# A change to a kernel

A Trainium2 kernel in Tile. Each change is traced through the code before it is run; then its result is given, and at the end why.

## The inputs

The reference program's inputs, by name, type and shape:

~~~text
x: float32 [128, 128, 256]
adj: float32 [128, 128, 128]
L0_gnn_w_se: float32 [3, 256]
L0_gnn_b_se: float32 [3]
L0_gnn_conv1_w: float32 [256, 256, 1]
L0_gnn_bn1_g: float32 [256]
L0_gnn_bn1_b: float32 [256]
L0_gnn_bn1_m: float32 [256]
L0_gnn_bn1_v: float32 [256]
L0_gnn_conv2_w: float32 [256, 256, 17]
L0_gnn_bn2_g: float32 [256]
L0_gnn_bn2_b: float32 [256]
L0_gnn_bn2_m: float32 [256]
L0_gnn_bn2_v: float32 [256]
L0_gnn_w_msg: float32 [256, 256]
L0_gnn_b_msg: float32 [256]
L0_gnn_w_ih: float32 [768, 512]
L0_gnn_b_ih: float32 [768]
L0_gnn_w_hh: float32 [768, 256]
L0_gnn_b_hh: float32 [768]
L1_gnn_W1: float32 [5, 256, 512]
L1_gnn_b1: float32 [5, 512]
L1_gnn_W2: float32 [5, 512, 256]
L1_gnn_b2: float32 [5, 256]
L1_gnn_fusion_w: float32 [5]
~~~

## The kernel

This version passes the check below.

~~~python
from contextlib import ExitStack
import concourse.bass as bass
import concourse.tile as tile
from concourse import mybir
from concourse.masks import make_identity
from concourse._compat import with_exitstack
F32 = mybir.dt.float32
AF = mybir.ActivationFunctionType
ALU = mybir.AluOpType
AX = mybir.AxisListType
P = 128
EPS = 1e-5
KW = 17
PAD = 8
BB = 4
HG = 64
OUTW = 64
LW = 80
NP_ = LW // 2
WCH = 64
NR = 2 * LW - P
PARTS = [32, 32, 32, 16, 16]
NN = 25
HID = 512
GROUPS = [
    (25, [(0, 25)]),
    (9, [(0, 9)]),
    (7, [(0, 1), (9, 6)]),
    (6, [(6, 3), (12, 3)]),
    (6, [(3, 3), (9, 3)]),
]
def _packs(size, s):
    k = -(-size * s // (P // s * s))
    b = [j * size // k for j in range(k + 1)]
    return [(b[j], b[j + 1] - b[j]) for j in range(k)]
def _chunks(size):
    out = []
    for g, (s, _) in enumerate(GROUPS):
        n = 513
        for b0, nb in _packs(size, s):
            if n + nb * s > 512:
                out.append((g, []))
                n = 0
            out[-1][1].append((b0, nb))
            n += nb * s
    return out
V_BN1, V_BN2, V_IH, V_HH, V_B1, V_B2 = 0, 8, 16, 22, 28, 48
NV = 58
STOP = object()
@with_exitstack
def gnn_kernel(ctx: ExitStack, tc: tile.TileContext, io, out: bass.AP):
    nc = tc.nc
    x, adjT = io["x"], io["adjT"]
    B, N, D = x.shape
    C = D // P
    NBLK = B // BB
    T = BB * N
    NBH = HG // BB
    NH = B // HG
    cst = ctx.enter_context(tc.tile_pool(name="cst", bufs=1))
    dram = ctx.enter_context(tc.tile_pool(name="dram", bufs=1, space=bass.MemoryType.DRAM))
    psum = ctx.enter_context(tc.tile_pool(name="psum", bufs=8, space=bass.MemoryType.PSUM))
    def bank():
        return psum.tile([P, 512], F32, tag="bank", name="bank")
    def row(name, n):
        return bass.AP(tensor=io[name].tensor, offset=io[name].offset, ap=[[0, P], [1, n]])
    gt = cst.tile([P, LW], F32)
    nc.sync.dma_start(gt, io["gt"])
    vec = cst.tile([P, NV], F32)
    nc.sync.dma_start(vec, io["vec"])
    wse3 = cst.tile([P, C, 3], F32)
    nc.sync.dma_start(wse3, io["wse"].rearrange("(c p) o -> p c o", p=P))
    bse = cst.tile([67, 1], F32)
    nc.gpsimd.memset(bse, 0.0)
    for r in (0, 32, 64):
        nc.sync.dma_start(bse[r:r + 3, :], io["bse"])
    fd = cst.tile([P, 2 * LW], F32)
    nc.sync.dma_start(fd, io["fd"])
    idm = cst.tile([P, N], F32)
    nc.sync.dma_start(idm, io["idm"])
    wc1 = cst.tile([P, C, D], F32)
    nc.sync.dma_start(wc1, io["wc1"].rearrange("(c p) o -> p c o", p=P))
    ident = cst.tile([P, P], F32)
    make_identity(nc, ident)
    mhalf = cst.tile([P, BB], F32)
    nc.gpsimd.memset(mhalf, -0.5)
    bn = cst.tile([P, 2, 2, C], F32)
    for j, v0 in enumerate((V_BN1, V_BN2)):
        g, b, m, v = (vec[:, v0 + 2 * q:v0 + 2 * q + 2] for q in range(4))
        sc, sh = bn[:, j, 0, :], bn[:, j, 1, :]
        ve = cst.tile([P, C], F32, name=f"bnve{j}")
        nc.vector.tensor_scalar(ve, v, EPS, None, op0=ALU.add)
        rs = cst.tile([P, C], F32, name=f"bnrs{j}")
        nc.gpsimd.tensor_tensor(rs, ve, mhalf[:, :C], op=ALU.pow)
        nc.vector.tensor_mul(sc, g, rs)
        nc.vector.tensor_mul(ve, m, sc)
        nc.vector.tensor_sub(sh, b, ve)
    sc2, sh2 = bn[:, 1, 0, :], bn[:, 1, 1, :]
    bnb = cst.tile([P, 2 * C, P], F32)
    nc.vector.tensor_copy(bnb, bn[:, 0].rearrange("p q c -> p (q c)")[:, :, None].to_broadcast([P, 2 * C, P]))
    psb = bank()
    for q in range(2 * C):
        nc.tensor.matmul(psb[:, q * P:(q + 1) * P], bnb[:, q, :], ident, start=True, stop=True)
    bnr = cst.tile([P, 2, D], F32)
    nc.scalar.copy(bnr.rearrange("p q d -> p (q d)"), psb)
    sh1 = bnr[:, 1, :]
    nc.vector.tensor_mul(wc1, wc1, bnr[:, 0:1, :].to_broadcast([P, C, D]))
    brz = cst.tile([P, 4], F32)
    nc.vector.tensor_add(brz, vec[:, V_IH:V_IH + 4], vec[:, V_HH:V_HH + 4])
    wms = cst.tile([P, C, D], F32)
    bms = cst.tile([P, D], F32)
    wih = cst.tile([P, 2 * C, 3 * D], F32)
    whh = cst.tile([P, C, 3 * D], F32)
    fw = cst.tile([P, 5], F32)
    def layernorm(wk, dst, src, n):
        st = wk.tile([P, BB, 6], F32, tag="st", name="st", bufs=2)
        mv = wk.tile([P, BB, 2], F32, tag="mv", name="mv", bufs=2)
        for b in range(BB):
            nc.vector.bn_stats(st[:n, b, :], src[:n, b, :])
            nc.vector.bn_aggr(mv[:n, b, :], st[:n, b, :])
        ve = wk.tile([P, BB], F32, tag="ve", name="ve", bufs=2)
        nc.vector.tensor_scalar(ve[:n], mv[:n, :, 1], EPS, None, op0=ALU.add)
        rs = wk.tile([P, BB], F32, tag="rs", name="rs", bufs=2)
        nc.gpsimd.tensor_tensor(rs[:n], ve[:n], mhalf[:n, :BB], op=ALU.pow)
        for b in range(BB):
            nc.vector.tensor_scalar(dst[:n, b, :], src[:n, b, :], mv[:n, b, 0:1], rs[:n, b:b + 1],
                                    op0=ALU.subtract, op1=ALU.mult)
    htd = [dram.tile([P, C, T], F32, tag=f"ht{i}", name=f"htd{i}") for i in range(NBLK)]
    vd = dram.tile([C, D // WCH, P, LW, WCH], F32, tag="vd", name="vd")
    yd = [dram.tile([HG, 2, LW, D], F32, tag=f"yd{h}", name=f"yd{h}") for h in range(NH)]
    def weight_spectra(pool, c, q):
        w2 = pool.tile([P, WCH // 4, P], F32, tag="w2", name="w2", bufs=2)
        nc.sync.dma_start(w2, io["w2t"][:, c, q])
        sp = pool.tile([P, LW, WCH], F32, tag="sp", name="sp", bufs=2)
        for t in range(WCH // 16):
            ps = [bank() for _ in range(4)]
            for j in range(4):
                for r in range(4):
                    nc.tensor.matmul(ps[r][:, j * LW:(j + 1) * LW], w2[32 * r:32 * r + KW, 4 * t + j, :],
                                     gt[32 * r:32 * r + KW, :], start=True, stop=True)
            for r in range(4):
                o0 = t * 16 + 4 * r
                dst, s = sp[:, :, o0:o0 + 4], ps[r][:, :4 * LW].rearrange("p (j d) -> p d j", j=4)
                if r % 2:
                    nc.vector.tensor_copy(dst, s)
                else:
                    nc.scalar.copy(dst, s)
            yield
        nc.sync.dma_start(vd[c, q], sp)
    def head(wk, X, i):
        xt = wk.tile([P, BB, D], F32, tag="xt", name="xt", bufs=2)
        nc.sync.dma_start(xt, x[i * BB:(i + 1) * BB].rearrange("b n d -> n b d"))
        ln = wk.tile([P, BB, D], F32, tag="ln", name="ln", bufs=2)
        layernorm(wk, ln, xt, P)
        ht = wk.tile([P, C, T], F32, tag="ht", name="ht", bufs=2)
        for c in range(C):
            ps = bank()
            for b in range(BB):
                nc.tensor.transpose(ps[:, b * N:(b + 1) * N], ln[:, b, c * P:(c + 1) * P], ident)
            nc.scalar.activation(ht[:, c, :], ps, AF.Relu)
        nc.scalar.dma_start(htd[i], ht)
        h1 = wk.tile([P, BB, D], F32, tag="h1", name="h1", bufs=2)
        for h in range(BB // 2):
            ps = bank()
            pv = ps.rearrange("p (b d) -> p b d", b=2)
            for bb in range(2):
                b = 2 * h + bb
                for c in range(C):
                    nc.tensor.matmul(pv[:, bb, :], ht[:, c, b * N:(b + 1) * N], wc1[:, c, :],
                                     start=c == 0, stop=c == C - 1)
            hv = h1[:, 2 * h:2 * h + 2, :]
            nc.vector.tensor_tensor(hv, pv, sh1[:, None, :].to_broadcast([P, 2, D]), op=ALU.add)
            nc.scalar.activation(hv, hv, AF.Relu)
        yield
        g0 = (i * BB) % HG
        for c in range(C):
            xv = X[:, c].rearrange("p a k (w g) -> p (a k) w g", w=2)
            for h in range(BB // 2):
                ps = bank()
                for bb in range(2):
                    nc.tensor.matmul(ps[:, bb * 2 * LW:(bb + 1) * 2 * LW], h1[:, 2 * h + bb, c * P:(c + 1) * P], fd,
                                     start=True, stop=True)
                s = ps[:, :4 * LW].rearrange("p (g w d) -> p d w g", g=2, w=2)
                dst = xv[:, :, :, g0 + 2 * h:g0 + 2 * h + 2]
                for w in range(2):
                    if h:
                        nc.vector.tensor_copy(dst[:, :, w], s[:, :, w])
                    else:
                        nc.scalar.copy(dst[:, :, w], s[:, :, w])
        yield
    def heads(wk, X, h, between=None):
        todo = None
        for i in range(h * NBH, (h + 1) * NBH):
            nxt = head(wk, X, i)
            next(nxt)
            if between:
                between()
            if todo:
                next(todo)
            todo = nxt
        next(todo)
    def spectral(bp, X, h):
        for p0 in range(0, NP_, 4):
            ys = bp.tile([P, 4, 2, D], F32, tag="ys", name="ys", bufs=2)
            for p in range(p0, p0 + 4):
                if p % 2 == 0:
                    v = bp.tile([P, C, D // WCH, 4, WCH], F32, tag="v", name="v", bufs=3)
                    for c in range(C):
                        nc.sync.dma_start(v[:, c], vd[c, :, :, 2 * p:2 * p + 4, :].rearrange("q i d o -> i q d o"))
                vr, vi = v[:, :, :, 2 * (p % 2), :], v[:, :, :, 2 * (p % 2) + 1, :]
                a, d = X[:, :, p, 0, :], X[:, :, p, 1, :]
                y = ys[:, p - p0]
                ps = bank()
                if p == 0:
                    for k, (u, w) in enumerate(((a, vr), (d, vi))):
                        for c in range(C):
                            nc.tensor.matmul(ps[:, k * D:(k + 1) * D], u[:, c], w[:, c], start=c == 0, stop=c == C - 1)
                    nc.scalar.copy(y.rearrange("p k o -> p (k o)"), ps)
                    continue
                s = bp.tile([P, C, P], F32, tag="s", name="s", bufs=2)
                nc.vector.scalar_tensor_tensor(s, a, -2.0, d, op0=ALU.mult, op1=ALU.subtract)
                vs = bp.tile([P, C, D // WCH, WCH], F32, tag="vs", name="vs", bufs=3)
                nc.gpsimd.tensor_tensor(vs, vr, vi, op=ALU.add)
                p1 = bank()
                for c in range(C):
                    nc.tensor.matmul(p1[:, :D], a[:, c], vs[:, c], start=c == 0, stop=c == C - 1)
                k1 = bp.tile([P, D], F32, tag="k1", name="k1", bufs=2)
                nc.scalar.copy(k1, p1[:, :D])
                for k, (u, w) in enumerate(((s, vi), (d, vr))):
                    for c in range(C):
                        nc.tensor.matmul(ps[:, k * D:(k + 1) * D], u[:, c], w[:, c], start=c == 0, stop=c == C - 1)
                nc.vector.tensor_tensor(y, ps.rearrange("p (k o) -> p k o", k=2),
                                        k1[:, None, :].to_broadcast([P, 2, D]), op=ALU.add)
            for w in range(2):
                nc.scalar.dma_start(yd[h][:, w, 2 * p0:2 * p0 + 8, :].rearrange("g d o -> g (d o)"),
                                    ys[w * HG:(w + 1) * HG].rearrange("p a k o -> p (a k o)"))
    with ExitStack() as es:
        xp = es.enter_context(tc.tile_pool(name="xp", bufs=1))
        hk = es.enter_context(tc.tile_pool(name="hk", bufs=1))
        X = xp.tile([P, C, NP_, 2, P], F32)
        with ExitStack() as ws:
            wp = ws.enter_context(tc.tile_pool(name="wp", bufs=1))
            spectra = [weight_spectra(wp, c, q) for c in range(C) for q in range(D // WCH)]
            def some_spectra():
                for _ in range(4):
                    while spectra and next(spectra[0], STOP) is STOP:
                        spectra.pop(0)
            heads(hk, X, 0, some_spectra)
            while spectra:
                some_spectra()
        bp = es.enter_context(tc.tile_pool(name="bp", bufs=1))
        nc.sync.dma_start(wms, io["wms"].rearrange("(c p) o -> p c o", p=P))
        nc.sync.dma_start(bms, row("bms", D))
        nc.sync.dma_start(fw, row("fw", 5))
        nc.sync.dma_start(wih, io["wih"].rearrange("(c p) o -> p c o", p=P))
        nc.sync.dma_start(whh, io["whh"].rearrange("(c p) o -> p c o", p=P))
        spectral(bp, X, 0)
        for h in range(1, NH):
            heads(hk, X, h)
            spectral(bp, X, h)
    wk = ctx.enter_context(tc.tile_pool(name="wk", bufs=1))
    l1 = ctx.enter_context(tc.tile_pool(name="l1", bufs=2))
    loaded, hts = {}, {}
    def load(i):
        h, g0 = divmod(i * BB, HG)
        ht = wk.tile([P, C, T], F32, tag="ht", name="ht", bufs=3)
        nc.sync.dma_start(ht, htd[i])
        at = wk.tile([P, BB, N], F32, tag="at", name="at", bufs=2)
        nc.sync.dma_start(at, adjT[i * BB:(i + 1) * BB].rearrange("b m n -> m b n"))
        y = yd[h].rearrange("g w d o -> g (w d) o")[g0:g0 + BB]
        ym = wk.tile([P, BB, D], F32, tag="ym", name="ym", bufs=2)
        nc.sync.dma_start(ym, y[:, :P, :].rearrange("g r o -> r g o"))
        yr = wk.tile([P, D], F32, tag="yr", name="yr", bufs=2)
        for b in range(BB):
            nc.sync.dma_start(yr[b * NR:(b + 1) * NR, :], y[b, P:, :])
        xt = wk.tile([P, BB, D], F32, tag="xt", name="xt", bufs=3)
        nc.sync.dma_start(xt, x[i * BB:(i + 1) * BB].rearrange("b n d -> n b d"))
        loaded[i] = xt, at, ym, yr
        hts[i] = ht
    w1 = l1.tile([P, 5, C, HID], F32, bufs=1)
    w2 = l1.tile([P, 5, HID // P, D], F32, bufs=1)
    idr = wk.tile([P, T], F32)
    nc.sync.dma_start(idr, io["idr"])
    lt = wk.tile([67, T], F32)
    rt = wk.tile([67, T], F32)
    wse = wk.tile([P, C, 67], F32)
    nc.gpsimd.memset(wse, 0.0)
    for r in (0, 32, 64):
        nc.vector.tensor_copy(wse[:, :, r:r + 3], wse3)
    nc.gpsimd.memset(lt, 0.0)
    nc.gpsimd.memset(rt, 0.0)
    nc.gpsimd.memset(lt[32:35, :], -1.0)
    nc.gpsimd.memset(rt[64:67, :], -1.0)
    fmx = cst.tile([P, 1], F32)
    nc.vector.reduce_max(fmx, fw, axis=AX.X)
    fsb = cst.tile([P, 5], F32)
    nc.vector.tensor_scalar(fsb, fw, fmx, None, op0=ALU.subtract)
    fex = cst.tile([P, 5], F32)
    nc.scalar.activation(fex, fsb, AF.Exp)
    fsm = cst.tile([P, 1], F32)
    nc.vector.reduce_sum(fsm, fex, axis=AX.X)
    frc = cst.tile([P, 1], F32)
    nc.vector.reciprocal(frc, fsm)
    nw = cst.tile([P, 5], F32)
    nc.vector.tensor_scalar(nw, fex, frc, None, op0=ALU.mult)
    nb2 = cst.tile([P, 5, C], F32)
    nc.vector.tensor_mul(nb2, vec[:, V_B2:V_B2 + 5 * C].rearrange("p (g c) -> p g c", c=C),
                         nw[:, :, None].to_broadcast([P, 5, C]))
    bmask = {}
    for s, _ in GROUPS:
        if s in bmask:
            continue
        nb = P // s
        bm = cst.tile([P, nb], F32, name=f"bm{s}")
        nc.gpsimd.memset(bm, 1.0)
        nc.gpsimd.affine_select(out=bm, in_=bm, compare_op=ALU.is_ge, fill=0.0, base=0,
                                pattern=[[-s, nb]], channel_multiplier=1)
        nc.gpsimd.affine_select(out=bm, in_=bm, compare_op=ALU.is_ge, fill=0.0, base=s - 1,
                                pattern=[[s, nb]], channel_multiplier=-1)
        bmask[s] = bm
    A_s, xcs, msgs, outs = {}, {}, {}, {}
    def conv_out(i):
        ht = hts[i]
        _, _, ym, yr = loaded[i]
        xc = wk.tile([P, C, T], F32, tag="xc", name="xc", bufs=2)
        for o in range(C):
            ps = bank()
            nc.tensor.matmul(ps, yr[:, o * P:(o + 1) * P], idr, start=True, stop=False)
            for b in range(BB):
                nc.tensor.matmul(ps[:, b * N:(b + 1) * N], ym[:, b, o * P:(o + 1) * P], idm,
                                 start=False, stop=b == BB - 1)
            u = wk.tile([P, T], F32, tag="el", name="u", bufs=6)
            nc.vector.scalar_tensor_tensor(u, ps, sc2[:, o:o + 1], ht[:, o, :], op0=ALU.mult, op1=ALU.add)
            nc.scalar.activation(xc[:, o, :], u, AF.Relu, bias=sh2[:, o:o + 1])
            yield
        xcs[i] = xc
    def edge_terms(i):
        ht = hts[i]
        ps = bank()
        for c in range(C):
            nc.tensor.matmul(ps[:67, :], wse[:, c, :], ht[:, c, :], start=c == 0, stop=c == C - 1)
        nc.vector.tensor_scalar(lt[0:3, :], ps[0:3, :], bse[0:3, :], 2.0, op0=ALU.add, op1=ALU.mult)
        nc.vector.tensor_scalar(rt[0:3, :], ps[0:3, :], bse[0:3, :], None, op0=ALU.add)
        nc.scalar.activation(rt[32:35, :], ps[32:35, :], AF.Square, bias=bse[32:35, :])
        nc.scalar.activation(lt[64:67, :], ps[64:67, :], AF.Square, bias=bse[64:67, :])
    def edges(i):
        _, at, _, _ = loaded[i]
        pd = bank()
        for b in range(BB):
            s = slice(b * N, (b + 1) * N)
            nc.tensor.matmul(pd[:, s], lt[:, s], rt[:, s], start=True, stop=True)
        e = wk.tile([P, BB, N], F32, tag="e", name="e", bufs=2)
        nc.scalar.activation(e.rearrange("p b n -> p (b n)"), pd, AF.Exp)
        nc.vector.tensor_mul(e, e, at)
        A_s[i] = e
    def messages(i):
        ht = hts[i]
        msg = wk.tile([P, BB, D], F32, tag="msg", name="msg", bufs=2)
        for h in range(BB // 2):
            ps = bank()
            pv = ps.rearrange("p (b d) -> p b d", b=2)
            for bb in range(2):
                b = 2 * h + bb
                for c in range(C):
                    nc.tensor.matmul(pv[:, bb, :], ht[:, c, b * N:(b + 1) * N], wms[:, c, :],
                                     start=c == 0, stop=c == C - 1)
            mh = msg[:, 2 * h:2 * h + 2, :]
            nc.vector.tensor_tensor(mh, pv, bms[:, None, :].to_broadcast([P, 2, D]), op=ALU.add)
            nc.scalar.activation(mh, mh, AF.Relu)
        msgs[i] = msg
    def gates(i, between):
        ht, xc, e, msg = hts.pop(i), xcs.pop(i), A_s.pop(i), msgs.pop(i)
        xn = wk.tile([P, C, T], F32, tag="xn", name="xn")
        for c in range(C):
            ps = bank()
            for b in range(BB):
                nc.tensor.matmul(ps[:, b * N:(b + 1) * N], msg[:, b, c * P:(c + 1) * P], e[:, b, :],
                                 start=True, stop=True)
            if c:
                nc.vector.tensor_copy(xn[:, c, :], ps)
            else:
                nc.scalar.copy(xn[:, c, :], ps)
            between()
        hs = [ht[:, c, :] for c in range(C)]
        ins = [xc[:, c, :] for c in range(C)] + [xn[:, c, :] for c in range(C)]
        def product(col, with_in, with_h):
            ps = bank()
            terms = []
            if with_h:
                terms += [(whh[:, c, col:col + P], a) for c, a in enumerate(hs)]
            if with_in:
                terms += [(wih[:, c, col:col + P], a) for c, a in enumerate(ins)]
            for j, (w, a) in enumerate(terms):
                nc.tensor.matmul(ps, w, a, start=j == 0, stop=j == len(terms) - 1)
            between()
            return ps
        phs = [product(2 * D + q * P, False, True) for q in range(C)]
        o = wk.tile([P, C, T], F32, tag="o", name="o")
        for q in range(C):
            ph = phs[q]
            pr = product(q * P, True, True)
            r = wk.tile([P, T], F32, tag="el", name="r", bufs=6)
            nc.scalar.activation(r, pr, AF.Sigmoid, bias=brz[:, q:q + 1])
            pi = product(2 * D + q * P, True, False)
            nc.vector.scalar_tensor_tensor(r, ph, vec[:, V_HH + 4 + q:V_HH + 5 + q], r, op0=ALU.add, op1=ALU.mult)
            nn = wk.tile([P, T], F32, tag="el", name="nn", bufs=6)
            nc.vector.tensor_add(nn, pi, r)
            nc.scalar.activation(nn, nn, AF.Tanh, bias=vec[:, V_IH + 4 + q:V_IH + 5 + q])
            pz = product(D + q * P, True, True)
            z = wk.tile([P, T], F32, tag="el", name="z", bufs=6)
            nc.scalar.activation(z, pz, AF.Sigmoid, bias=brz[:, 2 + q:3 + q])
            nc.vector.tensor_sub(o[:, q, :], ht[:, q, :], nn)
            nc.vector.tensor_mul(o[:, q, :], o[:, q, :], z)
            nc.vector.tensor_add(o[:, q, :], o[:, q, :], nn)
        outs[i] = o
    def back(i):
        xt, _, _, _ = loaded.pop(i)
        o = outs.pop(i)
        for h in range(BB // 2):
            ps = bank()
            pv = ps.rearrange("p (b d) -> p b d", b=2)
            for bb in range(2):
                b = 2 * h + bb
                for c in range(C):
                    nc.tensor.transpose(pv[:, bb, c * P:(c + 1) * P], o[:, c, b * N:(b + 1) * N], ident)
            nc.vector.tensor_add(xt[:, 2 * h:2 * h + 2, :], pv, xt[:, 2 * h:2 * h + 2, :])
        k, b0 = where[i]
        for g, (s, runs) in enumerate(GROUPS):
            at = 0
            dst = xg[k][g][b0 * s:(b0 + BB) * s, :].rearrange("(b m) d -> m b d", b=BB)
            for r0, rn in runs:
                nc.sync.dma_start(dst[at:at + rn], xt[r0:r0 + rn])
                at += rn
        nc.sync.dma_start(out[i * BB:(i + 1) * BB, NN:, :].rearrange("b n d -> n b d"), xt[NN:, :, :])
    xg = [[dram.tile([size * s, D], F32, tag=f"xg{k}_{g}", name=f"xg{k}_{g}") for g, (s, _) in enumerate(GROUPS)]
          for k, size in enumerate(PARTS)]
    first_of = [sum(PARTS[:k]) for k in range(len(PARTS) + 1)]
    where = [next((k, i * BB - first_of[k]) for k in range(len(PARTS)) if i * BB < first_of[k + 1])
             for i in range(NBLK)]
    def pack_rows(k, g, b0, nb):
        s = GROUPS[g][0]
        n = nb * s
        adj = l1.tile([P, NN], F32, tag="adj", name="adj", bufs=4)
        r0 = (first_of[k] + b0) * s
        nc.sync.dma_start(adj[:n, :s], io[f"adj{g}"][r0:r0 + n, :])
        hg = l1.tile([P, D], F32, tag="hg", name="hg", bufs=4)
        nc.sync.dma_start(hg[:n], xg[k][g][b0 * s:b0 * s + n, :])
        deg = l1.tile([P, 5], F32, tag="deg", name="deg", bufs=4)
        st = l1.tile([P, 6], F32, tag="st", name="st", bufs=4)
        pw = l1.tile([P, 4], F32, tag="pw", name="pw", bufs=4)
        nc.vector.reduce_sum(deg[:n, 0:1], adj[:n, :s], axis=AX.X)
        nc.vector.tensor_scalar(deg[:n, 0:1], deg[:n, 0:1], 1.0, None, op0=ALU.add)
        nc.vector.tensor_scalar(deg[:n, 1:2], deg[:n, 0:1], 0.0, None, op0=ALU.is_equal)
        nc.vector.tensor_add(pw[:n, 0:1], deg[:n, 0:1], deg[:n, 1:2])
        nc.vector.bn_stats(st[:n], hg[:n])
        nc.vector.bn_aggr(deg[:n, 2:4], st[:n])
        nc.vector.tensor_scalar(pw[:n, 1:2], deg[:n, 3:4], EPS, None, op0=ALU.add)
        nc.gpsimd.tensor_tensor(pw[:n, 2:4], pw[:n, 0:2], mhalf[:n, 0:2], op=ALU.pow)
        dinv = deg[:n, 4:5]
        nc.vector.tensor_sub(dinv, pw[:n, 2:3], deg[:n, 1:2])
        nc.vector.tensor_scalar(hg[:n], hg[:n], deg[:n, 2:3], pw[:n, 3:4], op0=ALU.subtract, op1=ALU.mult)
        nc.scalar.activation(hg[:n], hg[:n], AF.Relu)
        bd = l1.tile([P, P], F32, tag="bd", name="bd", bufs=3)
        nc.vector.scalar_tensor_tensor(
            bd[:n, :n].rearrange("p (b m) -> p b m", b=nb), adj[:n, None, :s].to_broadcast([n, nb, s]), dinv,
            bmask[s][:n, :nb, None].to_broadcast([n, nb, s]), op0=ALU.mult, op1=ALU.mult)
        nc.vector.scalar_tensor_tensor(bd[:n, :n], ident[:n, :n], dinv, bd[:n, :n], op0=ALU.mult, op1=ALU.add)
        return hg, bd, dinv
    def pack_adj(n, hg, bd, dinv):
        pt = bank()
        nc.tensor.transpose(pt[:n, :n], bd[:n, :n], ident[:n, :n])
        nt = l1.tile([P, P], F32, tag="nt", name="nt", bufs=8)
        nc.vector.tensor_scalar(nt[:n, :n], pt[:n, :n], dinv, None, op0=ALU.mult)
        return hg, nt
    def layer1(k):
        f = l1.tile([P, C, max(PARTS), NN], F32, tag="f", name="f", bufs=1)
        chunks = _chunks(PARTS[k])
        packs = [(g, b0, nb) for g, ps in chunks for b0, nb in ps]
        rows, ready, late = {}, {}, []
        def prepare(j):
            if j + 3 < len(packs):
                rows[j + 3] = pack_rows(k, *packs[j + 3])
            if 0 <= j + 1 < len(packs):
                g, _, nb = packs[j + 1]
                ready[j + 1] = pack_adj(nb * GROUPS[g][0], *rows.pop(j + 1))
        def last(g, b0, nb, s2, nt):
            s, runs = GROUPS[g]
            n = nb * s
            po = bank()
            for c in range(C):
                nc.tensor.matmul(po[:, c * P:c * P + n], s2[:n, c * P:(c + 1) * P], nt[:n, :n], start=True, stop=True)
            og = None if g == 0 else l1.tile([P, C, P], F32, tag="og", name="og", bufs=2)
            for c in range(C):
                dst = og[:, c, :n] if g else f[:, c, b0:b0 + nb, :].rearrange("p b m -> p (b m)")
                nc.scalar.activation(dst, po[:, c * P:c * P + n], AF.Relu, bias=nb2[:, g, c:c + 1], scale=nw[:, g:g + 1])
            if g:
                at = 0
                ov = og[:, :, :n].rearrange("p c (b m) -> p c b m", b=nb)
                for r0, rn in runs:
                    for c in range(C):
                        fv = f[:, c, b0:b0 + nb, r0:r0 + rn]
                        nc.vector.tensor_add(fv, fv, ov[:, c, :, at:at + rn])
                    at += rn
        for j in range(-3, 0):
            prepare(j)
            yield
        j = 0
        for g, ps_ in chunks:
            s = GROUPS[g][0]
            tot = sum(nb for _, nb in ps_) * s
            ax = l1.tile([P, C, 512], F32, tag="ax", name="ax", bufs=2)
            nts, at = [], 0
            for _, nb in ps_:
                n = nb * s
                prepare(j)
                hg, nt = ready.pop(j)
                j += 1
                ps = bank()
                for c in range(C):
                    nc.tensor.matmul(ps[:, c * P:c * P + n], hg[:n, c * P:(c + 1) * P], nt[:n, :n], start=True, stop=True)
                nc.vector.tensor_copy(ax[:, :, at:at + n], ps[:, :C * P].rearrange("p (c m) -> p c m", c=C)[:, :, :n])
                nts.append(nt)
                at += n
                if late:
                    last(*late.pop(0))
                yield
            hh = l1.tile([P, HID // P, 512], F32, tag="hh", name="hh", bufs=1)
            for q in range(HID // P):
                ps = bank()
                for c in range(C):
                    nc.tensor.matmul(ps[:, :tot], w1[:, g, c, q * P:(q + 1) * P], ax[:, c, :tot],
                                     start=c == 0, stop=c == C - 1)
                b1 = vec[:, V_B1 + 4 * g + q:V_B1 + 4 * g + q + 1]
                if q % 2:
                    nc.vector.tensor_scalar(hh[:, q, :tot], ps[:, :tot], b1, 0.0, op0=ALU.add, op1=ALU.max)
                else:
                    nc.scalar.activation(hh[:, q, :tot], ps[:, :tot], AF.Relu, bias=b1)
                if late:
                    last(*late.pop(0))
                yield
            at = 0
            for (b0, nb), nt in zip(ps_, nts):
                n = nb * s
                ps = bank()
                for q in range(HID // P):
                    nc.tensor.matmul(ps[:n, :D], hh[:, q, at:at + n], w2[:, g, q, :], start=q == 0, stop=q == HID // P - 1)
                s2 = l1.tile([P, D], F32, tag="s2", name="s2", bufs=3)
                nc.scalar.copy(s2[:n, :], ps[:n, :D])
                at += n
                if late:
                    last(*late.pop(0))
                late.append((g, b0, nb, s2, nt))
                yield
        while late:
            last(*late.pop(0))
            yield
        n = BB * NN
        for b0 in range(0, PARTS[k], BB):
            x1 = l1.tile([P, D], F32, tag="x1", name="x1", bufs=3)
            nc.sync.dma_start(x1[:n], xg[k][0][b0 * NN:b0 * NN + n, :])
            ps = bank()
            for c in range(C):
                nc.tensor.transpose(ps[:n, c * P:(c + 1) * P], f[:, c, b0:b0 + BB, :].rearrange("p b m -> p (b m)"), ident)
            nc.vector.tensor_add(x1[:n], x1[:n], ps[:n, :D])
            for b in range(BB):
                nc.sync.dma_start(out[first_of[k] + b0 + b, :NN, :], x1[b * NN:(b + 1) * NN, :])
            yield
    def before_gates(i):
        edge_terms(i)
        yield
        messages(i)
        yield
        edges(i)
        yield
        yield from conv_out(i)
    def after_gates(i):
        back(i)
        yield
    load(0)
    load(1)
    for _ in before_gates(0):
        pass
    for g in range(5):
        nc.sync.dma_start(w1[:, g], io["w1"][g].rearrange("(c p) o -> p c o", p=P))
        nc.sync.dma_start(w2[:, g], io["w2"][g].rearrange("(c p) o -> p c o", p=P))
    layer1s = []
    for i in range(NBLK):
        first = []
        if i + 1 < NBLK:
            first.append(before_gates(i + 1))
        if i:
            first.append(after_gates(i - 1))
        def step():
            for q, k in ((first, 1), (layer1s, 2 if i * BB > first_of[-2] else 1)):
                for _ in range(k):
                    while q and next(q[0], STOP) is STOP:
                        q.pop(0)
        if i + 2 < NBLK:
            load(i + 2)
        gates(i, step)
        while first:
            step()
        for k in range(len(PARTS)):
            if i * BB == first_of[k + 1]:
                layer1s.append(layer1(k))
    for _ in after_gates(NBLK - 1):
        pass
    layer1s.append(layer1(len(PARTS) - 1))
    while layer1s:
        step()
def _spectral_constants():
    import numpy as np
    f = np.arange(1, NP_)
    def rows(t):
        t = np.asarray(t)
        c = np.cos(2 * np.pi * np.outer(np.arange(NP_ + 1), t) / LW)
        s = np.sin(2 * np.pi * np.outer(np.arange(NP_ + 1), t) / LW)
        return c, s
    gt = np.zeros((P, NP_, 2))
    fd = np.zeros((P, 2, NP_, 2))
    inv = np.zeros((2, NP_, 2, P))
    c, s = rows(np.arange(KW))
    for r in range(4):
        k = slice(32 * r, 32 * r + KW)
        gt[k, 0, 0], gt[k, 0, 1] = c[0], c[NP_]
        gt[k, 1:, 0], gt[k, 1:, 1] = c[f].T, s[f].T
    for w in range(2):
        n0, n1 = max(0, w * OUTW - PAD), min(P, w * OUTW + OUTW + PAD)
        c, s = rows(np.arange(n0, n1) - (w * OUTW - PAD))
        fd[n0:n1, w, 0, 0], fd[n0:n1, w, 0, 1] = c[0], c[NP_]
        fd[n0:n1, w, 1:, 0], fd[n0:n1, w, 1:, 1] = c[f].T, (-s[f] - c[f]).T
        c, s = rows(np.arange(OUTW))
        n = slice(w * OUTW, (w + 1) * OUTW)
        inv[w, 0, 0, n], inv[w, 0, 1, n] = c[0] / LW, c[NP_] / LW
        inv[w, 1:, 0, n], inv[w, 1:, 1, n] = 2 * c[f] / LW, -2 * s[f] / LW
    inv = inv.reshape(2 * LW, P)
    idr = np.zeros((BB, NR, BB, P))
    for b in range(BB):
        idr[b, :, b] = inv[P:]
    d = {"gt": gt.reshape(P, LW), "fd": fd.reshape(P, 2 * LW), "idm": inv[:P], "idr": idr.reshape(P, BB * P)}
    return {k: np.ascontiguousarray(v, dtype=np.float32) for k, v in d.items()}
def _lay_out(a):
    import numpy as np
    cc = np.ascontiguousarray
    def cols(v):
        return v.reshape(-1, P).T
    w = {k[7:]: v for k, v in a.items() if k.startswith("L0_gnn_")}
    l = {k[7:]: v for k, v in a.items() if k.startswith("L1_gnn_")}
    d = {"x": cc(a["x"]), "adjT": cc(a["adj"].transpose(0, 2, 1))}
    d["vec"] = cc(np.concatenate(
        [cols(w[f"bn{j}_{q}"]) for j in (1, 2) for q in "gbmv"]
        + [cols(w["b_ih"]), cols(w["b_hh"]), cols(l["b1"]), cols(l["b2"])], axis=1))
    d["wse"] = cc(w["w_se"].T)
    d["bse"] = cc(w["b_se"].reshape(3, 1))
    d["wc1"] = cc(w["conv1_w"][:, :, 0].T)
    w2 = w["conv2_w"].reshape(-1, WCH // 16, 4, 4, 2, P, KW).transpose(2, 6, 4, 0, 1, 3, 5)
    d["w2t"] = np.zeros((4, 32) + w2.shape[2:], np.float32)
    d["w2t"][:, :KW] = w2
    d["w2t"] = d["w2t"].reshape(P, 2, -1, WCH // 4, P)
    d.update(_spectral_constants())
    d["wms"] = cc(w["w_msg"].T)
    d["bms"] = cc(w["b_msg"])
    d["wih"] = cc(w["w_ih"].T)
    d["whh"] = cc(w["w_hh"].T)
    d["w1"] = cc(l["W1"])
    d["w2"] = cc(l["W2"])
    d["fw"] = cc(l["fusion_w"])
    for g, (s, runs) in enumerate(GROUPS):
        idx = [r0 + j for r0, rn in runs for j in range(rn)]
        d[f"adj{g}"] = cc(a["adj"][:, idx][:, :, idx].reshape(-1, s))
    return d
def kernel(**inputs):
    import numpy as np
    import concourse.bacc as bacc
    from concourse.bass_utils import run_bass_kernel_spmd
    data = _lay_out({k: np.asarray(v) for k, v in inputs.items()})
    nc = bacc.Bacc("TRN2", target_bir_lowering=False, num_devices=1)
    arrays, io = {}, {}
    for name, a in data.items():
        arrays[f"in_{name}_dram"] = a
        io[name] = nc.dram_tensor(f"in_{name}_dram", a.shape, mybir.dt.from_np(a.dtype), kind="ExternalInput").ap()
    out = nc.dram_tensor("out_0_dram", data["x"].shape, F32, kind="ExternalOutput").ap()
    with tile.TileContext(nc) as tc:
        gnn_kernel(tc, io, out)
    r = run_bass_kernel_spmd(nc, [arrays], core_ids=[0])
    return r.results[0]["out_0_dram"]
~~~

## The check

Each version is built for the chip and then run in the instruction-level simulator with its race detector on. The run must end, and the outputs must be finite and agree with the reference within bounds. A version can fail by a data race, a semaphore race, a deadlock, NaN or inf, wrong values, a read of memory that it has not written, or a refusal by the build. The simulator fills memory that was never written with NaN and refuses most reads of bytes that still belong to an earlier tile. Tile gives a tile its slot at its first write; tiles of one tag take their slots in the order in which the code first writes them, while other ready work may be reordered; a deadlock over slots is found when the kernel is built.

## Change 1, to the kernel above

~~~diff
--- before.py
+++ after.py
@@ -68,12 +68,6 @@
     nc.sync.dma_start(gt, io["gt"])
     vec = cst.tile([P, NV], F32)
     nc.sync.dma_start(vec, io["vec"])
-    wse3 = cst.tile([P, C, 3], F32)
-    nc.sync.dma_start(wse3, io["wse"].rearrange("(c p) o -> p c o", p=P))
-    bse = cst.tile([67, 1], F32)
-    nc.gpsimd.memset(bse, 0.0)
-    for r in (0, 32, 64):
-        nc.sync.dma_start(bse[r:r + 3, :], io["bse"])
     fd = cst.tile([P, 2 * LW], F32)
     nc.sync.dma_start(fd, io["fd"])
     idm = cst.tile([P, N], F32)
@@ -107,8 +101,8 @@
     nc.vector.tensor_mul(wc1, wc1, bnr[:, 0:1, :].to_broadcast([P, C, D]))
     brz = cst.tile([P, 4], F32)
     nc.vector.tensor_add(brz, vec[:, V_IH:V_IH + 4], vec[:, V_HH:V_HH + 4])
-    wms = cst.tile([P, C, D], F32)
-    bms = cst.tile([P, D], F32)
+    wms = cst.tile([P, C, D + 3], F32)
+    bms = cst.tile([P, D + 3], F32)
     wih = cst.tile([P, 2 * C, 3 * D], F32)
     whh = cst.tile([P, C, 3 * D], F32)
     fw = cst.tile([P, 5], F32)
@@ -250,7 +244,7 @@
                 some_spectra()
         bp = es.enter_context(tc.tile_pool(name="bp", bufs=1))
         nc.sync.dma_start(wms, io["wms"].rearrange("(c p) o -> p c o", p=P))
-        nc.sync.dma_start(bms, row("bms", D))
+        nc.sync.dma_start(bms, row("bms", D + 3))
         nc.sync.dma_start(fw, row("fw", 5))
         nc.sync.dma_start(wih, io["wih"].rearrange("(c p) o -> p c o", p=P))
         nc.sync.dma_start(whh, io["whh"].rearrange("(c p) o -> p c o", p=P))
@@ -281,16 +275,10 @@
     w2 = l1.tile([P, 5, HID // P, D], F32, bufs=1)
     idr = wk.tile([P, T], F32)
     nc.sync.dma_start(idr, io["idr"])
-    lt = wk.tile([67, T], F32)
-    rt = wk.tile([67, T], F32)
-    wse = wk.tile([P, C, 67], F32)
-    nc.gpsimd.memset(wse, 0.0)
-    for r in (0, 32, 64):
-        nc.vector.tensor_copy(wse[:, :, r:r + 3], wse3)
-    nc.gpsimd.memset(lt, 0.0)
-    nc.gpsimd.memset(rt, 0.0)
-    nc.gpsimd.memset(lt[32:35, :], -1.0)
-    nc.gpsimd.memset(rt[64:67, :], -1.0)
+    lr = wk.tile([P, 2, BB, 32], F32)
+    nc.gpsimd.memset(lr, 0.0)
+    nc.gpsimd.memset(lr[:, 0, :, 3:4], -1.0)
+    nc.gpsimd.memset(lr[:, 1, :, 4:5], 1.0)
     fmx = cst.tile([P, 1], F32)
     nc.vector.reduce_max(fmx, fw, axis=AX.X)
     fsb = cst.tile([P, 5], F32)
@@ -307,7 +295,7 @@
     nc.vector.tensor_mul(nb2, vec[:, V_B2:V_B2 + 5 * C].rearrange("p (g c) -> p g c", c=C),
                          nw[:, :, None].to_broadcast([P, 5, C]))
     bmask = {}
-    for s, _ in GROUPS:
+    for s in [s for s, _ in GROUPS] + [32]:
         if s in bmask:
             continue
         nb = P // s
@@ -318,7 +306,7 @@
         nc.gpsimd.affine_select(out=bm, in_=bm, compare_op=ALU.is_ge, fill=0.0, base=s - 1,
                                 pattern=[[s, nb]], channel_multiplier=-1)
         bmask[s] = bm
-    A_s, xcs, msgs, outs = {}, {}, {}, {}
+    A_s, xcs, msgs, outs, lrs = {}, {}, {}, {}, {}
     def conv_out(i):
         ht = hts[i]
         _, _, ym, yr = loaded[i]
@@ -334,40 +322,45 @@
             nc.scalar.activation(xc[:, o, :], u, AF.Relu, bias=sh2[:, o:o + 1])
             yield
         xcs[i] = xc
-    def edge_terms(i):
+    def messages(i):
         ht = hts[i]
+        msg = wk.tile([P, BB, D], F32, tag="msg", name="msg", bufs=2)
+        for b in range(BB):
+            ps = bank()
+            for c in range(C):
+                nc.tensor.matmul(ps[:, :D + 3], ht[:, c, b * N:(b + 1) * N], wms[:, c, :], start=c == 0, stop=c == C - 1)
+            nc.vector.tensor_tensor(msg[:, b, :], ps[:, :D], bms[:, :D], op=ALU.add)
+            nc.vector.tensor_tensor(lr[:, 1, b, 0:3], ps[:, D:D + 3], bms[:, D:], op=ALU.add)
+            if b % 2:
+                nc.scalar.activation(msg[:, b - 1:b + 1, :], msg[:, b - 1:b + 1, :], AF.Relu)
+                if b == 1:
+                    yield
+        msgs[i] = msg
+        sv = lr[:, 1, :, 0:3]
+        nc.vector.tensor_scalar(lr[:, 0, :, 0:3], sv, 2.0, None, op0=ALU.mult)
+        s2 = wk.tile([P, BB, 3], F32, tag="sse", name="sse", bufs=2)
+        nc.vector.tensor_mul(s2, sv, sv)
+        nc.vector.reduce_sum(lr[:, 1, :, 3:4], s2, axis=AX.X)
+        nc.vector.tensor_scalar(lr[:, 0, :, 4:5], lr[:, 1, :, 3:4], -1.0, None, op0=ALU.mult)
+        yield
         ps = bank()
-        for c in range(C):
-            nc.tensor.matmul(ps[:67, :], wse[:, c, :], ht[:, c, :], start=c == 0, stop=c == C - 1)
-        nc.vector.tensor_scalar(lt[0:3, :], ps[0:3, :], bse[0:3, :], 2.0, op0=ALU.add, op1=ALU.mult)
-        nc.vector.tensor_scalar(rt[0:3, :], ps[0:3, :], bse[0:3, :], None, op0=ALU.add)
-        nc.scalar.activation(rt[32:35, :], ps[32:35, :], AF.Square, bias=bse[32:35, :])
-        nc.scalar.activation(lt[64:67, :], ps[64:67, :], AF.Square, bias=bse[64:67, :])
+        for k in range(2):
+            nc.tensor.transpose(ps[:, k * P:(k + 1) * P], lr[:, k].rearrange("p b r -> p (b r)"), ident)
+        lt = wk.tile([P, P], F32, tag="lt", name="lt", bufs=2)
+        nc.scalar.copy(lt, ps[:, :P])
+        rt = wk.tile([P, BB, N], F32, tag="rt", name="rt", bufs=1)
+        nc.vector.tensor_tensor(rt, ps[:, None, P:2 * P].to_broadcast([P, BB, N]),
+                                bmask[32][:, :, None].to_broadcast([P, BB, N]), op=ALU.mult)
+        lrs[i] = lt, rt
     def edges(i):
         _, at, _, _ = loaded[i]
+        lt, rt = lrs.pop(i)
         pd = bank()
-        for b in range(BB):
-            s = slice(b * N, (b + 1) * N)
-            nc.tensor.matmul(pd[:, s], lt[:, s], rt[:, s], start=True, stop=True)
+        nc.tensor.matmul(pd, lt, rt.rearrange("p b n -> p (b n)"), start=True, stop=True)
         e = wk.tile([P, BB, N], F32, tag="e", name="e", bufs=2)
         nc.scalar.activation(e.rearrange("p b n -> p (b n)"), pd, AF.Exp)
         nc.vector.tensor_mul(e, e, at)
         A_s[i] = e
-    def messages(i):
-        ht = hts[i]
-        msg = wk.tile([P, BB, D], F32, tag="msg", name="msg", bufs=2)
-        for h in range(BB // 2):
-            ps = bank()
-            pv = ps.rearrange("p (b d) -> p b d", b=2)
-            for bb in range(2):
-                b = 2 * h + bb
-                for c in range(C):
-                    nc.tensor.matmul(pv[:, bb, :], ht[:, c, b * N:(b + 1) * N], wms[:, c, :],
-                                     start=c == 0, stop=c == C - 1)
-            mh = msg[:, 2 * h:2 * h + 2, :]
-            nc.vector.tensor_tensor(mh, pv, bms[:, None, :].to_broadcast([P, 2, D]), op=ALU.add)
-            nc.scalar.activation(mh, mh, AF.Relu)
-        msgs[i] = msg
     def gates(i, between):
         ht, xc, e, msg = hts.pop(i), xcs.pop(i), A_s.pop(i), msgs.pop(i)
         xn = wk.tile([P, C, T], F32, tag="xn", name="xn")
@@ -566,13 +559,10 @@
                 nc.sync.dma_start(out[first_of[k] + b0 + b, :NN, :], x1[b * NN:(b + 1) * NN, :])
             yield
     def before_gates(i):
-        edge_terms(i)
-        yield
-        messages(i)
-        yield
-        edges(i)
+        yield from messages(i)
         yield
         yield from conv_out(i)
+        edges(i)
     def after_gates(i):
         back(i)
         yield
@@ -650,16 +640,14 @@
     d["vec"] = cc(np.concatenate(
         [cols(w[f"bn{j}_{q}"]) for j in (1, 2) for q in "gbmv"]
         + [cols(w["b_ih"]), cols(w["b_hh"]), cols(l["b1"]), cols(l["b2"])], axis=1))
-    d["wse"] = cc(w["w_se"].T)
-    d["bse"] = cc(w["b_se"].reshape(3, 1))
     d["wc1"] = cc(w["conv1_w"][:, :, 0].T)
     w2 = w["conv2_w"].reshape(-1, WCH // 16, 4, 4, 2, P, KW).transpose(2, 6, 4, 0, 1, 3, 5)
     d["w2t"] = np.zeros((4, 32) + w2.shape[2:], np.float32)
     d["w2t"][:, :KW] = w2
     d["w2t"] = d["w2t"].reshape(P, 2, -1, WCH // 4, P)
     d.update(_spectral_constants())
-    d["wms"] = cc(w["w_msg"].T)
-    d["bms"] = cc(w["b_msg"])
+    d["wms"] = cc(np.concatenate([w["w_msg"], w["w_se"]]).T)
+    d["bms"] = cc(np.concatenate([w["b_msg"], w["b_se"]]))
     d["wih"] = cc(w["w_ih"].T)
     d["whh"] = cc(w["w_hh"].T)
     d["w1"] = cc(l["W1"])
~~~

### Trace

1. The diff, hunk by hunk.
- `wse3` and `bse` are removed with their loads.
- `wms` becomes [128, 2, 259] and `bms` [128, 259]; the `bms` load reads `D + 3` values.
- `lt`, `rt`, `wse` give way to one tile `lr` [128, 2, 4, 32] in `wk`, set by three GpSimd memsets.
- `bmask` gains key 32, shape [128, 4]; the dict `lrs` is new.
- `edge_terms` goes. `messages` becomes a generator with one bank per batch element, writes `lr`, transposes it into a bank, and fills new tags `sse`, `lt` (bufs 2), `rt` (bufs 1).
- `edges` becomes one matmul over a whole bank.
- `before_gates` runs `messages`, `conv_out`, then `edges`.
- The host appends `w_se` and `b_se` to `wms` and `bms`.

2. Shapes. `vec` gives two columns per norm parameter, so C = 2 and D = 256. `ht[:, c, :]` is filled from a whole bank, so T = 512 and N = 128. PARTS sums to 128, so NBLK = 32. The host `wms` is (259, 256) transposed, which rearranges to [128, 2, 259]. The output `ps[:, :D + 3]` is 259 fp32 columns, inside one bank, and `start=c == 0` opens each group in a fresh bank.

3. Arithmetic. The old `lt` held 2s, −1, s² and the old `rt` held s, s², −1, which gives 2·s_m·s_n − |s_n|² − |s_m|². In the new code, `lr[:, 0, b]` holds 2s in columns 0..2, −1 in column 3, and −|s|² in column 4. `lr[:, 1, b]` holds s, then |s|² in column 3, then 1 in column 4. The product is 2·s_m·s_n − |s_n|² − |s_m|², the same. Columns 5..31 are zero from `memset(lr, 0.0)` and never rewritten. The Relu touches only `msg`, at b = 1 for rows 0:2 and at b = 3 for rows 2:4.

4. Does the single matmul keep the batch elements apart? After the transpose, partition 32b + r of `lt` holds term r of element b, with column m as the node. `rt[p, b', n]` is the second transpose times `bmask[32][p, b']`. The two `affine_select` calls keep p − 32b' ≥ 0 and 31 + 32b' − p ≥ 0, so the mask is 1 for p in 32b'..32b'+31. Then `pd[m, b', n]` sums only over the rows of element b', the layout `at` has. All masked values are finite, so multiplying by zero makes no NaN.

5. Order of the generators. In trip i, `first` holds `before_gates(i + 1)` and then `after_gates(i - 1)`. `while first: step()` drains both, so `edges(i + 1)` after the last yield runs before `gates(i + 1)` pops `A_s`. `lrs[i]` is set in the third segment of `messages`, before `edges`. For block 0 the plain `for` loop does the same.

6. Slots. `rt` has one slot: `rt(i + 1)` waits for the matmul of `edges(i)`, traced a trip earlier and dependent on nothing later. `at(i + 2)` needs the slot of `at(i)`, freed by `edges(i)` in trip i − 1. `e(i + 1)` needs `e(i − 1)`, last read in `gates(i − 1)`. `lr` is one tile, and its rewrite for i + 1 follows the transposes of i through Tile's write-after-read edge.

7. PSUM pressure. `phs[1]` is held until q = 1 while other banks turn over. `gates` calls `between` 10 times. The segments of `before_gates` take 2, 2, 0, 1, 1, 1 banks, and `edges` with `back` takes 3 in the seventh call; the old first seven calls took 1, 2, 1, 1, 1, 2, 0. The third yield of `messages` does not exist, so the exact split is: b = 0, 1 (2 banks); b = 2, 3 (2 banks); transposes, ending at the bare `yield` (1); `conv_out` twice (1, 1); `edges` plus `back` (3) in the sixth call. Each of these banks is read and freed within its own segment. Tile allocates from a free pool of 8, and only `ph`, `pr`, `pi` are held across a call, so no cycle forms.

8. Two engines on one bank. `nc.scalar.copy(lt, ps[:, :P])` and the VectorE multiply from `ps[:, None, P:2 * P]` read the same bank and quadrants. The Trainium skill, "PSUM — Partial Sum Buffer", states that two engines reading one bank × quadrant collide, even on disjoint columns. Both reads are of the one tile `ps`, and Tile serialises a same-bank pair of two engines within a tensor, which orders them. The two transposes write disjoint columns with full 128-row tiles and accumulate nothing.

9. Operand legality. Each VectorE instruction takes at most one PSUM tensor input, the limit that page sets: `ps` with `bms`, `ps` with `bmask[32]`. The broadcast keeps partitions in dim 0 and puts the zero step in a later dim. `tensor_mul(s2, sv, sv)` has both inputs at partition 0. `reduce_sum` maps [128, 4, 3] to [128, 4, 1]. `lr[:, k]` rearranges to 128 contiguous elements. The first memset covers all of `lr` and so overlaps each of the other two, so Tile orders them after it. The name `s2` is local to `messages`.

10. Space per partition, in bytes, second phase.
- `cst`: gt 320, vec 256, fd 640, idm 512, wc1 2048, ident 512, bnb 2048, bnr 2048, brz and other small tiles about 700, wms 2072, bms 1036, wih 12288, whh 6144, masks about 300. That is about 31,000.
- `wk`, unchanged: ht 12288, at 4096, ym 8192, yr 2048, xt 12288, idr 2048, xc 8192, el 12288, e 4096, msg 8192, xn 4096, o 4096, which is 81,920.
- `wk`, old extras: 2048 + 2048 + 536 = 4632. New extras: lr 1024, sse about 128, lt 1024, rt 2048, which is 4224.
- `l1`: w1 and w2 40,960, f 6400, ax 8192, hh 8192, hg 4096, nt 4096, s2 3072, x1 3072, og 2048, bd 1536, small tiles about 800. That is about 82,500.
The total is near 199,600 against about 212,992, and `wk` shrinks by about 400. In the first phase `cst` grows by 24 + 12 + 16 and loses `wse3` (24) and `bse` (4); with padding the net is some tens of bytes. The exact first-phase margin depends on the other pools open then, which are not summed here.

11. Removed blocks. The deleted loads and copies carried only Tile-made waits on tiles that no longer exist. No line still names `wse`, `bse` or `edge_terms`. The summation order of |s|² changes only at fp32 rounding level.

12. Weighing. No step leads to a failure. The riskiest new access is the pair of reads of the transpose bank from ScalarE and VectorE, closed because both name the single tile from `ps = bank()`. Next come a builder refusal of the broadcast PSUM operand or the 259-column matmul, and the first-phase space margin. The forecast is a pass.

Verdict before the run: it passes the check (chance of passing: 80 in 100).

### Result

The version passed the check. It also gave the right result on a Trainium2 chip.

## Why change 1 passed

A near version failed with a data race:

~~~text
PsumBankConflict: PSUM bank conflict (core 0): PE WRITE(bank_4718) and the earlier PE WRITE(bank_4718) both use PSUM bank 2, partitions 0-31, and nothing orders them: the earlier instruction is PE instruction #1781 and engine PE is only synchronized with PE instructions through #1770. PSUM collision: two Tensor Engine matmuls from different row tiles (stationary operands at SBUF partitions 0 and 32, tiling mode 32x128) write the same PSUM bank quadrant (partitions 0-127 and 0-127) without ordering. The PE array runs different row tiles of one tiling mode concurrently; on trn2 this is NRT error 1004 (PSUM_COLLISION) at 4 or more fp32 columns per matmul and silently wrong sums at 1-2 columns.
[cut]
~~~

From that version to this one:

~~~diff
--- before.py
+++ after.py
@@ -296,5 +296,5 @@
                          nw[:, :, None].to_broadcast([P, 5, C]))
     bmask = {}
-    for s, _ in GROUPS:
+    for s in [s for s, _ in GROUPS] + [32]:
         if s in bmask:
             continue
@@ -347,14 +347,15 @@
         for k in range(2):
             nc.tensor.transpose(ps[:, k * P:(k + 1) * P], lr[:, k].rearrange("p b r -> p (b r)"), ident)
-        lrt = wk.tile([P, 2, P], F32, tag="lrt", name="lrt", bufs=2)
-        nc.vector.tensor_copy(lrt, ps[:, :2 * P].rearrange("p (k m) -> p k m", k=2))
-        lrs[i] = lrt
+        lt = wk.tile([P, P], F32, tag="lt", name="lt", bufs=2)
+        nc.scalar.copy(lt, ps[:, :P])
+        rt = wk.tile([P, BB, N], F32, tag="rt", name="rt", bufs=1)
+        nc.vector.tensor_tensor(rt, ps[:, None, P:2 * P].to_broadcast([P, BB, N]),
+                                bmask[32][:, :, None].to_broadcast([P, BB, N]), op=ALU.mult)
+        lrs[i] = lt, rt
     def edges(i):
         _, at, _, _ = loaded[i]
-        lrt = lrs.pop(i)
+        lt, rt = lrs.pop(i)
         pd = bank()
-        for b in range(BB):
-            r = slice(32 * b, 32 * b + 5)
-            nc.tensor.matmul(pd[:, b * N:(b + 1) * N], lrt[r, 0, :], lrt[r, 1, :], start=True, stop=True)
+        nc.tensor.matmul(pd, lt, rt.rearrange("p b n -> p (b n)"), start=True, stop=True)
         e = wk.tile([P, BB, N], F32, tag="e", name="e", bufs=2)
         nc.scalar.activation(e.rearrange("p b n -> p (b n)"), pd, AF.Exp)
~~~

The most fragile place is the distance product in `edges`. After the transpose, element b's five terms sit on partitions 32b to 32b+4. The near version ran one matmul per element on `lrt[r, 0, :]` with `r = slice(32 * b, 32 * b + 5)`, all four into the one bank `pd`. The message reports two TensorE writes to PSUM bank 2, stationary operands at partitions 0 and 32, unordered. It names no source line; likely these are b = 0 and b = 1.

The deciding rule is in the message and in the Trainium skill, "PSUM — Partial Sum Buffer", which agree: different row tiles of one tiling mode must not write one bank quadrant at the same time. At 128 columns per matmul both give error 1004; no chip run of the near version is shown.

This version issues `nc.tensor.matmul(pd, lt, rt.rearrange("p b n -> p (b n)"), start=True, stop=True)`: one writer, all 128 rows. The multiply by `bmask[32]` zeroes the other elements' rows in `rt`, so each 128-column block sums only its own terms.

The original `edges` also put four matmuls in `pd`, but `lt[:, s]` always started at partition 0, one row tile. `weight_spectra` uses four row tiles safely because each writes its own `ps[r]`.

The trace in hindsight. The forecast was right. Step 4 decided it: the mask makes the single matmul exact. The trace never noted that this form avoids a row-tile collision, and step 12 ranked the two reads of `ps` first.

Step 7 has two false statements. "2, 2, 0, 1, 1, 1 banks" with 3 "in the seventh call" is really 2, 2, 1, 1, 1, then 3 in the sixth, as the step itself corrected. "only `ph`, `pr`, `pi` are held across a call" omits `pz`: `product` calls `between()` before returning it.

Step 10 left the exact first-phase margin open. The result settles that, the broadcast PSUM operand and the 259-column matmul: the build accepted all three.

To carry over. When a change packs several small contractions onto partitions 0, 32, 64 and 96, check the start partition of each matmul's operands against the bank it writes. Different row tiles of one tiling mode must not write one PSUM bank quadrant without ordering; separate PSUM tiles cure that, and so does one masked full-height matmul in their place.
